# Graph attention layer with sparse neighbour lists and a dense fallback

A Trainium2 kernel in raw Bass, and a series of changes to it. Each change is traced through the code, then its result is given.

The nodes are processed in four chunks: the sync engine loads `x` and `adj`, the vector engine makes layer-norm statistics and adds biases, the scalar engine normalises rows, and the tensor engine transposes and projects them. `find_edges` turns each tile of `adj` into a row of zeros and ones in the eight-row `edges` ring; `make_keys` packs four such rows into keys in PSUM, from which the vector engine picks candidates and lists the edges. Nodes are then ranked into slots, gpsimd gathers their rows, and `finish` runs attention and the MLP. `tally` checks that every edge was listed, and a flag selects a dense path otherwise. The buffer `arena` is shared between phases, and explicit semaphores order all engines.

## The inputs

The reference program's inputs, by name, type and shape:

~~~text
x: float32 [2048, 256]
adj: int32 [2048, 2048]
nodemask: int32 [2048]
L0_gnn_h_target: float32 [2048, 256]
L0_gnn_ln1_scale: float32 [256]
L0_gnn_ln1_bias: float32 [256]
L0_gnn_Wq: float32 [256, 256]
L0_gnn_bq: float32 [256]
L0_gnn_Wk: float32 [256, 256]
L0_gnn_bk: float32 [256]
L0_gnn_Wv: float32 [256, 256]
L0_gnn_bv: float32 [256]
L0_gnn_Wo: float32 [256, 256]
L0_gnn_bo: float32 [256]
L0_gnn_ln2_scale: float32 [256]
L0_gnn_ln2_bias: float32 [256]
L0_gnn_W1: float32 [256, 1024]
L0_gnn_W2: float32 [1024, 256]
~~~

## The kernel

This version passes the check below. Parts that the changes do not touch are left out, as marked.

~~~python
from contextlib import ExitStack
import concourse.bass as bass
from concourse import mybir
ALU = mybir.AluOpType
ACT = mybir.ActivationFunctionType
AX = mybir.AxisListType
F32 = mybir.dt.float32
F16 = mybir.dt.float16
BF16 = mybir.dt.bfloat16
I32 = mybir.dt.int32
U32 = mybir.dt.uint32
P = 128
EPS = 1e-5
NEG = -1e30
LOWEST = -3.0e38
ds = bass.ds
def graph_attention(nc, x, adj, nodemask, h_target, ln1_scale, ln1_bias, Wq, bq, Wk, bk, Wv, bv, Wo, bo,
                    ln2_scale, ln2_bias, W1, W2, out):
    N, D = x.shape
    H = 8
    HD = D // H
    DF = W1.shape[1]
    TILES = N // P
    DK = D // P
    FK = DF // P
    CH = 512
    CT = CH // P
    CHUNKS = N // CH
    Q_SCALE = 1.0 / float(HD) ** 0.5
    KV = 2 * D
    TAB = 3 * D
    SLOTS = [16, 8, 7, 6, 5, 5, 5, 4, 4, 4, 3, 3, 3, 2, 2, 2]
    CLASSES = [9, 8, 7, 6, 5, 4, 3, 2]
    NCLS = len(CLASSES)
    ROOM = [P * sum(s >= d for s in SLOTS) for d in CLASSES]
    ORDER = list(range(TILES - 1, -1, -1))
    PICKS = 16
    EXT = 2 + PICKS
    COLS = sum(2 + s for s in SLOTS)
    col_of = [sum(2 + s for s in SLOTS[:i]) for i in range(TILES)]
    QUARTERS = 4
    QT = TILES // QUARTERS
    UB = 4
    CW = P // UB
    SEG = 128
    SEGS = N // SEG
    KEY = 4096
    STEEP = 1.0e7
    CELLS = QUARTERS * UB
    AR = 4
    ER = 8
    TR = 9
    CR = 3
    YR = 2
    LEAD = 3
    PIECE = 5
    FIRST_ROWS, STEP_ROWS = 15, 6.5
    RING = 62
    HALF = N // 2
    HPG = 4
    GROUPS = H // HPG
    LR = 4
    DENSE_UNITS = TILES * H
    ctx = ExitStack()
    with ctx:
        def sb(name, shape, dt=F32):
            return ctx.enter_context(nc.sbuf_tensor(name, shape, dt))
        def sem(name):
            return ctx.enter_context(nc.semaphore(name))
        kv_dram = nc.dram_tensor("kv_scratch", (N + 1, KV), F32).ap()
        tab_dram = nc.dram_tensor("tab_scratch", (N, TAB), F32).ap()
        ctx_dram = nc.dram_tensor("ctx_scratch", (N, D), F32).ap()
# ... lines 73 to 130 left out
        h2_t = sb("h2_t", [P, 2, DK, P])
        gelu_t = sb("gelu_t", [P, 2, FK, P])
        y_sum = sb("y_sum", [P, 2, D])
        y_out = sb("y_out", [P, YR, D])
        stats_late = sb("stats_late", [P, 2, 6])
        moments_late = sb("moments_late", [P, 2, 2, 2])
        var_late = sb("var_late", [P, 2, 2])
        rstd_late = sb("rstd_late", [P, 2, 2])
        shift_late = sb("shift_late", [P, 2, 2])
        bits = gelu_t[:, 1, 0:FK // 2, :].bitcast(I32)
        vals = gelu_t[:, 1, FK // 2:FK, :]
        arena = sb("arena", [P, RING * KV])
        adj_sb = arena[:, 0:AR * N].bitcast(I32).rearrange("p (r n) -> p r n", r=AR)
        at = AR * N
        edges = arena[:, at:at + ER * N // 2].bitcast(BF16).rearrange("p (r n) -> p r n", r=ER)
        at += ER * N // 2
        row_number = arena[0:1, at - 2 * N:at].bitcast(I32).rearrange("p (r n) -> p r n", r=2)
        bias_part = tab[0:1, :, :].rearrange("p r n -> p (r n)")[:, N // 2:N // 2 + KV // 2].bitcast(BF16)
        tok = arena[:, at:at + 4 * CT * D].rearrange("p (s r c d) -> p s r c d", s=2, r=2, c=CT)
        hi_hot = arena[:, at:at + CELLS * TILES].rearrange("p (c n) -> p c n", c=CELLS)
        lo_hot = arena[:, at + 256:at + 256 + CELLS * P // 2].bitcast(F16).rearrange("p (c n) -> p c n", c=CELLS)
        spread = arena[:, at + 1280:at + 1280 + CELLS * COLS // 2].bitcast(F16).rearrange("p (c n) -> p c n", c=CELLS)
        at += 4 * CT * D
        h_t = arena[:, at:at + 4 * DK * CH].rearrange("p (s r k n) -> p s r k n", s=2, r=2, k=DK)
        at += 4 * DK * CH
        wkv = arena[:, at:at + DK * KV].rearrange("p (k n) -> p k n", k=DK)
        at += DK * KV
        wq_id = arena[:, at:at + DK * KV].rearrange("p (k n) -> p k n", k=DK)
        at += DK * KV
        bkv_bc = arena[:, at:at + KV]
# ... lines 161 to 197 left out
        bank = [ctx.enter_context(nc.psum_tensor(f"bank{i}", [P, CH], F32)) for i in range(4)]
        score = [ctx.enter_context(nc.psum_tensor(f"score{i}", [P, HALF], F32)) for i in range(2)]
# ... lines 200 to 227 left out
        bias_step = sem("bias_step")
        bias_ready = sem("bias_ready")
        kv_saved = [sem(f"kv_saved{r}") for r in range(CT)]
        qh_saved = [sem(f"qh_saved{r}") for r in range(CT)]
        v_added = sem("v_added")
        mean_projected = sem("mean_projected")
        mean_copied = sem("mean_copied")
        mean_saved = sem("mean_saved")
        edges_ready = sem("edges_ready")
        coded = sem("coded")
        keys_read = sem("keys_read")
        pick_step = sem("pick_step")
        classed = sem("classed")
        class_summed = sem("class_summed")
        class_spread = sem("class_spread")
        rank_summed = sem("rank_summed")
        spread_ready = sem("spread_ready")
        lo_ready = sem("lo_ready")
        placed = sem("placed")
# ... lines 247 to 250 left out
        def pieces_of(m):
            edge = SLOTS[ORDER[m]]
            parts = (edge + PIECE - 1) // PIECE
            return [(edge * k // parts, edge * (k + 1) // parts) for k in range(parts)]
# ... lines 255 to 305 left out
        path_done = sem("path_done")
        lone_waits = {eng.engine: sem(f"lone_waits_{n}") for n, eng in (("sp", nc.sync), ("dve", nc.vector), ("pool", nc.gpsimd))}
        block = ctx.enter_context(nc.Block())
        N_LN = 2
        N_WEIGHTS = 6
        N_LATE = 6
        ENGINES = 5
        QK = N // CH
        def wait_alone(eng, semaphore, value):
            eng.wait_ge(semaphore, value)
            eng.sem_inc(lone_waits[eng.engine], 1)
        def is_last(t):
            return isinstance(t, int) and t == TILES - 1
        def read_flag(eng):
            eng.wait_ge(flag_ready, 1)
            return eng.value_load(dense_flag[0:1, 0:1], min_val=0, max_val=1)
        def edges_free(eng, t):
            if t >= ER:
                eng.wait_ge(coded, QK * (t // QT - ER // QT + 1))
        def pair_of_res(n):
            return n if n < TILES else n + 2
        def pair_of_y(n):
            return pair_of_res(n) + 2
        ring_at, ring_free = [], []
        for m in range(TILES):
            need = SLOTS[ORDER[m]]
            begin = ring_at[-1] + SLOTS[ORDER[m - 1]] if m else 0
            if begin + need > RING:
                begin = 0
# ... lines 335 to 337 left out
        KEYS, VALUES = 0, 1
# ... lines 339 to 343 left out
        def work_in(stretch):
            stage, m, a, b = stretch
            return (0.6 * (b - a) + 0.1 + (0.7 if b == SLOTS[ORDER[m]] else 0.0) if stage == KEYS else
                    0.6 * (b - a) + (0.65 if a == 0 else 0.35))
# ... lines 348 to 359 left out
        def edge_rows(m):
            return kv_ring[:, ring_at[m]:ring_at[m] + SLOTS[ORDER[m]], :]
        def node_of(n):
            if n >= TILES:
                return node[:, n - TILES:n - TILES + 1]
            at = col_of[ORDER[n]] + 1
            return place_value[:, at:at + 1]
        @block.sync
        def _(sp):
            def load_x(s, c):
                src = (x if s == 0 else h_target).rearrange("(c t p) d -> p c t d", p=P, t=CT)
                sp.dma_start(tok[:, s, c % 2, :, :], src[:, c, :, :]).then_inc(x_loaded[s][c % 2], 16)
            def load_adj(t):
                if t >= AR:
                    sp.wait_ge(edges_ready, t - AR + 1)
                sp.dma_start(adj_sb[:, t % AR, :], adj[t * P:(t + 1) * P, :]).then_inc(adj_loaded[t % AR], 16)
            load_x(0, 0)
            for w, a in enumerate((ln1_scale, ln1_bias)):
# ... lines 378 to 414 left out
                def load_q(t, g):
                    sp.dma_start(q_tile[:, g, :], q_t[:, g, ds(t * P, P)]).then_inc(q_stacked[g], 16)
# ... lines 417 to 436 left out
            for r in range(CT):
                sp.wait_ge(kv_saved[r], 16 * CHUNKS)
                sp.wait_ge(qh_saved[r], 16 * CHUNKS)
            sp.wait_ge(x_copied, 16)
            sp.wait_ge(mean_saved, 16)
        @block.gpsimd
        def _(pool):
# ... lines 444 to 471 left out
            for k in range(DK):
                pool.tensor_copy(wq_id[:, k, D + k * P:D + (k + 1) * P], ident[:, :]).then_inc(select_ready, 1)
            pool.memset(ones_bf[:, :], 1.0).then_inc(bias_ready, 1)
            pool.memset(bias_rows[:, :], 0.0).then_inc(bias_step, 1)
            pool.wait_ge(bias_loaded, 32)
            pool.tensor_scalar(bqo[:, 0:D], bqo[:, 0:D], Q_SCALE, None, ALU.mult).then_inc(bias_step, 1)
            for w in range(3):
                pool.wait_ge(bias_step, 2 + 3 * w)
                pool.tensor_copy(bias_part, bqo).then_inc(bias_step, 1)
                pool.wait_ge(bias_step, 3 + 3 * w)
                pool.tensor_tensor(bqo, bqo, bias_part, ALU.subtract).then_inc(bias_step, 1)
                pool.wait_ge(bias_step, 4 + 3 * w)
                pool.tensor_copy(bias_rows[32 * w:32 * w + 1, :], bias_part).then_inc(bias_step, 1)
            pool.wait_ge(bias_step, 11)
            pool.sem_inc(bias_ready, 1)
# ... lines 487 to 497 left out
            pool.wait_ge(const_ready, 2)
            pool.memset(key_rows[64:65, :], float((2 ** UB - 1) * KEY)).then_inc(const_ready, 1)
            pool.wait_ge(const_ready, 3)
            pool.memset(code_weights[:, :], 0.0).then_inc(const_step, 1)
# ... lines 502 to 519 left out
            for k, places_of_class in enumerate(ROOM):
                pool.memset(room[:, k:k + 1], float(places_of_class)).then_inc(const_step, 1)
            pool.wait_ge(const_step, 14 + UB + NCLS)
            pool.sem_inc(const_ready, 1)
# ... lines 524 to 528 left out
            def fetch(m, j):
# ... lines 530 to 533 left out
                if j < 0:
                    if m >= TR:
                        pool.wait_ge(y_sum_ready, m - TR + 1)
                    pool.indirect_dma_start(tab[:, m % TR, :], None, tab_dram[:, :], at).then_inc(gathered[m][piece], 16)
                else:
                    if j == 0 and ring_free[m]:
# ... lines 540 to 542 left out
            def fetch_dense(n):
                t, r = n - TILES, n % TR
                pool.wait_ge(y_sum_ready, n - TR + 1)
                pool.dma_start(tab[:, r, D:TAB], tab_dram[t * P:(t + 1) * P, D:TAB]).then_inc(rows_loaded[r], 16)
            def rsqrt_pair(pair, some):
                pool.wait_ge(centred, pair + 1)
                pool.tensor_tensor(rstd_late[:, pair % 2, some], var_late[:, pair % 2, some], minus_half[:, some],
                                   ALU.pow).then_inc(rstd_late_ready, 1)
# ... lines 551 to 559 left out
            def finish(lo):
                hi = lo + TILES
                for s in range(lo - LEAD, hi + 1):
                    step = s - lo
                    begin = fetched_by[step - 1] if step > -LEAD else 0
                    middle = (begin + fetched_by[step]) // 2 if step > -LEAD else fetched_by[step]
                    if lo == 0:
                        for m, j in rows_to_fetch[begin:middle]:
                            fetch(m, j)
                    else:
                        for n in range(lo if step == -LEAD else s + TR - 1, min(s + TR, hi)):
                            fetch_dense(n)
                    some = slice(0 if s + 1 < hi else 1, 2 if s > lo else 1)
                    if s + 1 >= lo:
                        if s > lo + 1:
                            pool.wait_ge(h2_ready, min(s, hi))
                            pool.wait_ge(y_ready, s - 2)
                        rsqrt_pair(pair_of_res(s + 1) if s + 1 < hi else pair_of_y(s - 1), some)
                    if lo == 0:
                        for m, j in rows_to_fetch[middle:fetched_by[step]]:
                            fetch(m, j)
                    if s > lo:
                        save(s - 1)
                for r in range(YR):
                    pool.wait_ge(y_saved[r], 16 * (hi // YR))
            pool.wait_ge(places_ready, 3)
            pool.wait_ge(coded, QK * QUARTERS)
            pool.wait_ge(projected, 2 * TILES)
            for r in range(CT):
                pool.wait_ge(kv_saved[r], 16 * CHUNKS)
                pool.wait_ge(qh_saved[r], 16 * CHUNKS)
            pool.wait_ge(mean_saved, 16)
            pool.wait_ge(x_copied, 16)
            finish(0)
            pool.sem_inc(late_done, 1)
            flag = read_flag(pool)
            with pool.If(flag == 0):
# ... lines 597 to 601 left out
        def _(pe):
            pe.wait_ge(ident_ready, 1)
            def turn_rows(c, s):
                pe.wait_ge(normed, CT * (2 * c + s + 1))
                for half in range(2):
                    n = 4 * c + 2 * s + half
                    if n >= 2:
                        pe.wait_ge(h_copied, DK * (n - 1))
                    for k in range(DK):
                        for i in range(2):
                            mm = pe.transpose(turn_ps[n % 2][:, (2 * k + i) * P:(2 * k + i + 1) * P],
                                              tok[:, s, c % 2, 2 * half + i, k * P:(k + 1) * P], ident[:, :])
                    mm.then_inc(h_turned, 1)
            def project(c, s):
                weights = wkv if s == 0 else wq_id
                for i in range(CT):
                    n = 2 * CT * c + CT * s + i
                    pe.wait_ge(h_copied, DK * (4 * c + 2 * s + i // 2 + 1))
                    if i >= 2:
                        pe.wait_ge(kv_read if s == 0 else qh_read, CT * c + i - 1)
                    elif s == 1:
                        pe.wait_ge(kv_read, CT * c + i + 3)
                    elif c > 0:
                        pe.wait_ge(qh_read, CT * c + i - 1)
                    if n == CT:
                        pe.wait_ge(small_ready, 2)
                        pe.wait_ge(select_ready, DK)
                        pe.wait_ge(bias_ready, 2)
                    if s == 1:
                        pe.matmul(proj_ps[n % 2], ones_bf[:, :], bias_rows[:, :], start=True, stop=False)
                    for k in range(DK):
                        mm = pe.matmul(proj_ps[n % 2], h_t[:, s, c % 2, k, i * P:(i + 1) * P], weights[:, k, :],
                                       start=(k == 0 and s == 0), stop=(k == DK - 1))
                    mm.then_inc(projected, 1)
            def make_keys(q):
                if q == 0:
                    pe.wait_ge(const_ready, 5)
                pe.wait_ge(edges_ready, QT * (q + 1))
                for n in range(QK):
                    if q > 0:
                        pe.wait_ge(keys_read, QK * (q - 1) + n + 1)
                    pe.matmul(code_ps[n], ones_bf[:, :], key_rows[:, n * CH:(n + 1) * CH], start=True, stop=False,
                              skip_group_check=True)
                    for j in range(QT):
                        mm = pe.matmul(code_ps[n][CW * j:CW * (j + 1), :], code_weights[:, :],
                                       edges[:, (QT * q + j) % ER, n * CH:(n + 1) * CH], start=False, stop=True,
                                       skip_group_check=True)
                    mm.then_inc(coded, 1)
            turn_rows(0, 0)
            turn_rows(0, 1)
            pe.wait_ge(weights_loaded, 16 * N_WEIGHTS)
            for c in range(CHUNKS):
                project(c, 0)
                if c > 0:
                    make_keys(c - 1)
                if c + 1 < CHUNKS:
                    turn_rows(c + 1, 0)
                project(c, 1)
                if c + 1 < CHUNKS:
                    turn_rows(c + 1, 1)
            make_keys(QUARTERS - 1)
            pe.wait_ge(const_ready, 6)
            pe.wait_ge(v_added, TILES)
            pe.wait_ge(kv_read, TILES)
            pe.wait_ge(qh_read, TILES)
            pe.matmul(proj_ps[0][0:CW, 0:D], mean_ones[:, :], v_total[:, :], start=True, stop=True).then_inc(mean_projected, 1)
            classes_flat = in_class[:, :, :].rearrange("p k c -> p (k c)")
            pe.wait_ge(classed, 1)
            pe.wait_ge(h_copied, DK * 4 * CHUNKS)
            pe.matmul(turn_ps[0][:, 0:1], classes_flat, ones_bf[:, 0:1], start=True, stop=True).then_inc(class_summed, 1)
            pe.matmul(turn_ps[1][:, 0:P], below[:, :], classes_flat, start=True, stop=False)
# ... lines 673 to 675 left out
            for c in range(CELLS):
                if c % QT == 0:
                    pe.wait_ge(lo_ready, c // QT + 1)
                mm = pe.matmul(proj_ps[1][:, 0:COLS], lo_hot[:, c, :], spread[:, c, :], start=(c == 0), stop=(c == CELLS - 1))
            mm.then_inc(placed, 1)
# ... lines 681 to 720 left out
            def add_h2(n):
                for k in range(DK):
                    mm = pe.matmul(ff_ps[:, k * P:(k + 1) * P], h2_t[:, n % 2, k, :], ident[:, :], start=False, stop=True,
                                   skip_group_check=True)
                mm.then_inc(ff_ready, 1)
            def finish(lo):
                hi = lo + TILES
                for s in range(lo - LEAD, hi):
                    if s >= lo:
                        mlp_in(s, 0)
                    if lo == 0 and lo <= s + 2 < hi:
                        turn_context(s + 2)
                    if s >= lo:
                        mlp_in(s, 1)
                    if lo <= s + 2 < hi:
                        project_out(s + 2)
                    if s >= lo:
                        mlp_out(s, 0)
                        mlp_out(s, 1)
                    if lo <= s + 1 < hi:
                        turn_h2(s + 1)
                    if s >= lo:
                        add_h2(s)
                pe.wait_ge(ff_ready, hi)
# ... lines 745 to 850 left out
        def _(act):
            def normalise(c, s):
                act.wait_ge(rstd_ready, 2 * c + s + 1)
                for i in range(CT):
                    rows = tok[:, s, c % 2, i, :]
                    act.activation(rows, rows, ACT.Identity, bias=shift[:, s, i:i + 1],
                                   scale=rstd[:, s, i:i + 1]).then_inc(normed, 1)
            def copy_turned(c, s):
                if c >= 2:
                    act.wait_ge(projected, 2 * CT * (c - 2) + CT * (s + 1))
                for half in range(2):
                    n = 4 * c + 2 * s + half
                    act.wait_ge(h_turned, n + 1)
                    for k in range(DK):
                        act.activation(h_t[:, s, c % 2, k, half * 2 * P:(half + 1) * 2 * P],
                                       turn_ps[n % 2][:, 2 * k * P:2 * (k + 1) * P], ACT.Identity,
                                       bias=ln1_col[:, 1, k:k + 1], scale=ln1_col[:, 0, k:k + 1]).then_inc(h_copied, 1)
            def copy_projected(c):
                for i in range(CT):
                    n = 2 * CT * c + CT + i
                    act.wait_ge(projected, n + 1)
                    if c > 0:
                        act.wait_ge(qh_saved[i], 16 * c)
                    act.copy(qh_out[:, i, :], proj_ps[n % 2]).then_inc(qh_read, 1)
            def save_rows(c, s):
                for i in range(CT):
                    t = CT * c + i
                    act.wait_ge(kv_read if s == 0 else qh_read, t + 1)
                    if s == 0:
                        act.dma_start(kv_dram[1 + t * P:1 + (t + 1) * P, :], kv_out[:, i, :]).then_inc(kv_saved[i], 16)
                    else:
                        act.dma_start(tab_dram[t * P:(t + 1) * P, 0:KV], qh_out[:, i, :]).then_inc(qh_saved[i], 16)
            def find_edges(t):
                act.wait_ge(adj_loaded[t % AR], 16 * (t // AR + 1))
                edges_free(act, t)
                act.activation(edges[:, t % ER, :], adj_sb[:, t % AR, :], ACT.Relu, bias=1.0, scale=-STEEP,
                               accum_out=tally[:, 0, t:t + 1]).then_inc(edges_ready, 1)
            def load_w(dst, a):
                act.dma_start(dst, a.rearrange("(k p) n -> p k n", p=P)).then_inc(weights_loaded, 16)
            load_w(wkv[:, :, 0:D], Wk)
            load_w(wkv[:, :, D:KV], Wv)
            act.dma_start(node_i[:, :], nodemask.rearrange("(t p) -> p t", p=P),
                          allow_slow_non_contiguous=True).then_inc(weights_loaded, 16)
            load_w(wq_id[:, :, 0:D], Wq)
            for dst, a in ((bqo[:, 0:D], bq), (bqo[:, D:KV], bo)):
                act.dma_start(dst, a.rearrange("(a n) -> a n", a=1)).then_inc(bias_loaded, 16)
            for dst, a in ((bkv_bc[:, 0:D], bk), (bkv_bc[:, D:KV], bv)):
                act.dma_start(dst, a.partition_broadcast(P)).then_inc(weights_loaded, 16)
            for s in range(2):
                normalise(0, s)
            act.wait_ge(ln_loaded, 16 * N_LN)
            for s in range(2):
                copy_turned(0, s)
            for c in range(CHUNKS):
                if c + 1 < CHUNKS:
                    normalise(c + 1, 0)
                    normalise(c + 1, 1)
                find_edges(QT * c)
                if c + 1 < CHUNKS:
                    copy_turned(c + 1, 0)
                save_rows(c, 0)
                find_edges(QT * c + 1)
                copy_projected(c)
                find_edges(QT * c + 2)
                if c + 1 < CHUNKS:
                    copy_turned(c + 1, 1)
                save_rows(c, 1)
                find_edges(QT * c + 3)
            act.wait_ge(const_ready, 6)
            act.wait_ge(mean_projected, 1)
            act.copy(row_zero[:, D:KV], proj_ps[0][0:1, 0:D]).then_inc(mean_copied, 1)
            act.wait_ge(mean_copied, 1)
            act.dma_start(kv_dram[0:1, :], row_zero[:, :]).then_inc(mean_saved, 16)
            def copy_context(n):
                if n >= 2:
                    act.wait_ge(attn_ready, n - 1)
                if n < TILES:
                    act.wait_ge(ctxt_turned, n + 1)
                    act.copy(ctx_t[:, n % 2, :, :].rearrange("p k n -> p (k n)"), ctxt_ps[:, 0:D]).then_inc(ctxt_copied, 1)
                else:
                    t = n - TILES
                    act.copy(ctx_t[:, n % 2, :, :], q_t[:, :, t * P:(t + 1) * P]).then_inc(ctxt_copied, 1)
            def exponential(m):
                act.wait_ge(shifted, m + 1)
                part = logits[:, m % 3, 0:SLOTS[ORDER[m]], :]
                act.activation(part, part, ACT.Exp).then_inc(exp_done, 1)
            def gelu(n, half):
                act.wait_ge(hidden_ready, 2 * n + half + 1)
                if n >= 2:
                    act.wait_ge(ff_ready, n - 1)
                act.activation(gelu_t[:, n % 2, 4 * half:4 * half + 4, :].rearrange("p a b -> p (a b)"),
                               hid_ps[2 * (n % 2) + half], ACT.Gelu_apprx_tanh).then_inc(gelu_ready, 1)
            def normalise_res(n):
# ... lines 944 to 947 left out
                act.activation(h2[:, n % 2, :], res[:, n % 2, :], ACT.Identity, bias=shift_late[:, pair % 2, 0:1],
                               scale=rstd_late[:, pair % 2, 0:1]).then_inc(h2_ready, 1)
            def normalise_y(n):
                pair = pair_of_y(n)
# ... lines 952 to 954 left out
                act.activation(y_out[:, n % YR, :], y_sum[:, n % 2, :], ACT.Identity, bias=shift_late[:, pair % 2, 1:2],
                               scale=rstd_late[:, pair % 2, 1:2]).then_inc(y_ready, 1)
            def copy_h2(n):
                act.wait_ge(h2_turned, n + 1)
                if n >= 2:
                    act.wait_ge(ff_ready, n - 1)
                for k in range(DK):
                    act.activation(h2_t[:, n % 2, k, :], h2t_ps[:, k * P:(k + 1) * P], ACT.Identity,
                                   bias=ln2_col[:, 1, k:k + 1], scale=ln2_col[:, 0, k:k + 1]).then_inc(h2_copied, 1)
            def finish(lo):
                hi = lo + TILES
                for s in range(lo - LEAD, hi + 1):
                    if lo <= s + 2 < hi:
                        copy_context(s + 2)
                    if lo <= s < hi:
                        gelu(s, 0)
                        gelu(s, 1)
                    if lo == 0:
                        for stage, m, _, b in edge_work[s]:
                            if stage == KEYS and b == SLOTS[ORDER[m]]:
                                exponential(m)
                    if lo <= s + 1 < hi:
                        normalise_res(s + 1)
                    if s > lo:
                        normalise_y(s - 1)
                    if lo <= s + 1 < hi:
                        copy_h2(s + 1)
                act.wait_ge(y_ready, hi)
            finish(0)
            act.sem_inc(late_done, 1)
            flag = read_flag(act)
            with act.If(flag == 0):
                act.sem_inc(path_done, 1)
            with act.Else():
                for s in range(2):
                    for t in range(TILES):
                        for k in range(DK):
                            act.wait_ge(kt_turned, (s * TILES + t) * DK + k + 1)
                            act.copy((kt_all if s == 0 else q_t)[:, k, t * P:(t + 1) * P],
                                     banks[k][:, 0:P]).then_inc(kt_copied, 1)
                def dense_exponential(t, h, first):
# ... lines 996 to 998 left out
                    act.activation(dense_logits[:, h % LR, :], dense_logits[:, h % LR, :], ACT.Exp, bias=negmax[:, h:h + 1],
                                   scale=1.0, accum_out=sums[:, h:h + 1]).then_inc(probs_ready, 1)
                def copy_quarter(t, h, q, free):
                    u = t * H + h
                    act.wait_ge(quarter_turned, QUARTERS * u + q + 1)
                    if q == 0 and not free:
                        act.wait_ge(ctx_done, u - 1)
                    act.copy(probs_t[:, h % 2, 4 * q:4 * q + 4, :].rearrange("p a b -> p (a b)"),
                             turned[q % 2][:, :]).then_inc(copied_act, 1)
                def copy_ctx(n, units, first):
                    act.wait_ge(ctx_done, units)
                    if not first:
                        act.wait_ge(ctx_back, n)
                    act.copy(ctx_part, ctx_ps[:, :]).then_inc(ctx_copied, 1)
# ... lines 1013 to 1038 left out
        def _(dve):
            dve.wait_ge(ident_ready, 1)
            def row_stats(c, s):
                dve.wait_ge(x_loaded[s][c % 2], 16 * (c // 2 + 1))
                for i in range(CT):
                    dve.bn_stats(stats[:, s, i, :], tok[:, s, c % 2, i, :]).then_inc(stat_step, 1)
            def row_moments(c, s):
                base = 2 * CT * (2 * c + s)
                dve.wait_ge(stat_step, base + CT)
                for i in range(CT):
                    dve.bn_aggr(moments[:, s, i, :], stats[:, s, i, :]).then_inc(stat_step, 1)
                dve.wait_ge(stat_step, base + 2 * CT)
                if c > 0:
                    dve.wait_ge(rstd_ready, 2 * c + s - 1)
                dve.tensor_scalar(var_eps[:, s, :], moments[:, s, :, 1], EPS, None, ALU.add).then_inc(var_ready, 1)
                dve.tensor_scalar(minus_mean[:, s, :], moments[:, s, :, 0], -1.0, None, ALU.mult).then_inc(var_ready, 1)
            def add_bias(c, i):
                n, t = 2 * CT * c + i, CT * c + i
                dve.wait_ge(projected, n + 1)
                if c > 0:
                    dve.wait_ge(kv_saved[i], 16 * c)
                    dve.wait_ge(v_added, t - CT + 1)
                dve.scalar_tensor_tensor(out=kv_out[:, i, :], in0=proj_ps[n % 2], scalar=node[:, t:t + 1],
                                         in1=bkv_bc, op0=ALU.mult, op1=ALU.add).then_inc(kv_read, 1)
            def pick_bank(q, n):
                dve.wait_ge(coded, QK * q + n + 1)
                for g in range(CH // SEG):
                    at = 8 * (CH // SEG * n + g)
                    pick = dve.max(cand[:, q % 2, at:at + 8], code_ps[n][:, g * SEG:(g + 1) * SEG])
                pick.then_inc(keys_read, 1)
            PER_LIST = 2 + UB + 1 + 3 * UB
            def split_keys(q):
                base = PER_LIST * q
                dve.wait_ge(keys_read, QK * (q + 1))
                dve.tensor_copy(cand_i[:, :], cand[:, q % 2, :]).then_inc(pick_step, 1)
                dve.wait_ge(pick_step, base + 1)
                dve.tensor_scalar(cand_source[:, :], cand_i[:, :], KEY - 1, None, ALU.bitwise_and).then_inc(pick_step, 1)
                for b in range(UB):
                    dve.tensor_scalar(bits[:, b, :], cand_i[:, :], KEY.bit_length() - 1 + b, 1, ALU.logical_shift_right,
                                      ALU.bitwise_and).then_inc(pick_step, 1)
                dve.wait_ge(pick_step, base + 2 + UB)
                dve.tensor_tensor(vals[:, :, :], bits[:, :, :],
                                  cand_source[:, :].rearrange("p (a n) -> p a n", a=1).to_broadcast([P, UB, SEGS * 8]),
                                  ALU.mult).then_inc(pick_step, 1)
# ... lines 1083 to 1099 left out
            dve.wait_ge(weights_loaded, 16 * N_WEIGHTS)
            dve.tensor_scalar(node[:, :], node_i[:, :], 1.0, None, ALU.is_equal).then_inc(small_ready, 1)
            dve.tensor_scalar(wq_id[:, :, 0:D], wq_id[:, :, 0:D], Q_SCALE, None, ALU.mult).then_inc(small_ready, 1)
            dve.wait_ge(small_ready, 2)
            for c in range(CHUNKS):
                more = 1 < c + 1 < CHUNKS
# ... lines 1106 to 1108 left out
                add_bias(c, 1)
                if more:
                    row_moments(c + 1, 0)
                add_bias(c, 2)
                if more:
                    row_stats(c + 1, 1)
                add_bias(c, 3)
                if more:
                    row_moments(c + 1, 1)
                if c == 1:
                    dve.wait_ge(const_ready, 6)
                    dve.wait_ge(late_loaded, 16 * 3)
                    dve.tensor_copy(ext[:, :, 0], target_number[:, :]).then_inc(small_ready, 1)
                    dve.tensor_scalar(ext[:, :, 1], node_target[:, :, :].rearrange("p q b -> p (q b)"), 1.0, None,
                                      ALU.is_equal).then_inc(small_ready, 1)
                if c > 0:
                    for n in range(QK):
                        pick_bank(c - 1, n)
                if c > 0:
                    split_keys(c - 1)
                if c > 0:
                    list_edges(c - 1)
            last = QUARTERS - 1
            for n in range(QK):
                pick_bank(last, n)
            split_keys(last)
            list_edges(last)
# ... lines 1136 to 1139 left out
            dve.wait_ge(pick_step, listed + 1)
            dve.tensor_reduce(tally[:, 1, :], found[:, :, :], AX.X, ALU.add).then_inc(pick_step, 1)
            dve.wait_ge(pick_step, listed + 2)
            dve.tensor_scalar(capped[:, :], tally[:, 1, :], float(CLASSES[0]), float(CLASSES[-1]), ALU.min,
                              ALU.max).then_inc(pick_step, 1)
            dve.wait_ge(pick_step, listed + 3)
            dve.tensor_tensor(in_class[:, :, :],
                              capped[:, :].rearrange("p (a c) -> p a c", a=1).to_broadcast([P, NCLS, CELLS]),
                              classes[:, :].rearrange("p (k a) -> p k a", a=1).to_broadcast([P, NCLS, CELLS]),
                              ALU.is_equal).then_inc(classed, 1)
            dve.wait_ge(class_summed, 1)
            dve.tensor_copy(class_total[:, :], turn_ps[0][:, 0:1].to_broadcast([P, P])).then_inc(class_spread, 1)
# ... lines 1152 to 1165 left out
            dve.tensor_tensor(hi_hot[:, :, :],
                              rank_hi[:, :].rearrange("p (c a) -> p c a", a=1).to_broadcast([P, CELLS, TILES]),
                              numbers[:, 0:TILES].rearrange("p (a n) -> p a n", a=1).to_broadcast([P, CELLS, TILES]),
                              ALU.is_equal).then_inc(pick_step, 1)
            def spread_class(first, tiles):
                wide = 2 + SLOTS[first]
# ... lines 1172 to 1177 left out
            for d in sorted(set(SLOTS), reverse=True):
                spread_class(SLOTS.index(d), SLOTS.count(d))
            for g in range(CELLS // QT):
                some = slice(QT * g, QT * (g + 1))
                dve.tensor_tensor(lo_hot[:, some, :],
                                  rank_lo[:, some].rearrange("p (c a) -> p c a", a=1).to_broadcast([P, QT, P]),
                                  numbers[:, :].rearrange("p (a n) -> p a n", a=1).to_broadcast([P, QT, P]),
                                  ALU.is_equal).then_inc(lo_ready, 1)
            dve.wait_ge(placed, 1)
            dve.tensor_scalar(places[:, :], proj_ps[1][:, 0:COLS], float(N), None, ALU.min).then_inc(places_ready, 1)
            dve.tensor_scalar(place_mask[:, :], proj_ps[1][:, 0:COLS], 0.0, NEG, ALU.is_equal, ALU.mult).then_inc(places_ready, 1)
            dve.tensor_copy(place_value[:, :], proj_ps[1][:, 0:COLS]).then_inc(places_ready, 1)
            base = listed + 10
            dve.wait_ge(edges_ready, TILES)
            dve.tensor_reduce(tally_row[:, :], tally[:, :, :], AX.XY, ALU.add).then_inc(tally_ready, 1)
            dve.tensor_reduce(faults[:, 0:1], crowded[:, 0:NCLS - 1], AX.X, ALU.max).then_inc(pick_step, 1)
            dve.wait_ge(tally_turned, 1)
            dve.tensor_reduce(edge_total[:, :], turn_ps[0][0:1, 0:P], AX.X, ALU.add).then_inc(pick_step, 1)
            dve.wait_ge(pick_step, base + 2)
            dve.tensor_scalar(faults[:, 1:2], edge_total[:, :], float(N * N), None, ALU.not_equal).then_inc(pick_step, 1)
            dve.wait_ge(pick_step, base + 3)
            dve.tensor_reduce(dense_flag[:, :], faults[:, :], AX.X, ALU.max).then_inc(flag_ready, 1)
            dve.wait_ge(places_ready, 3)
            scored = weighed = 0
            def weigh_keys(m, a, b):
# ... lines 1203 to 1268 left out
            def weigh_edges(some):
                for stage, m, a, b in some:
                    if stage == KEYS:
                        weigh_keys(m, a, b)
                    else:
                        weigh_values(m, a, b)
            def add_target(n):
# ... lines 1276 to 1278 left out
                if n >= 2:
                    dve.wait_ge(h2_ready, n - 1)
                dve.tensor_tensor(res[:, n % 2, :], attn_ps[:, 0:D], tab[:, n % TR, D:2 * D], ALU.add).then_inc(res_ready, 1)
            def add_x(n):
                dve.wait_ge(ff_ready, n + 1)
                if n >= 2:
                    dve.wait_ge(y_ready, n - 1)
                dve.scalar_tensor_tensor(out=y_sum[:, n % 2, :], in0=ff_ps[:, 0:D], scalar=node_of(n),
                                         in1=tab[:, n % TR, 2 * D:TAB], op0=ALU.mult, op1=ALU.add).then_inc(y_sum_ready, 1)
            def pair_stats(pair, n_res, n_y):
                r = pair % 2
# ... lines 1290 to 1307 left out
            def pair_shift(pair, some):
                r = pair % 2
                dve.wait_ge(rstd_late_ready, pair + 1)
                dve.scalar_tensor_tensor(out=shift_late[:, r, some], in0=moments_late[:, r, some, 0], scalar=-1.0,
                                         in1=rstd_late[:, r, some], op0=ALU.mult, op1=ALU.mult).then_inc(shift_late_ready, 1)
            def finish(lo):
                hi = lo + TILES
                for s in range(lo - LEAD, hi + 1):
                    edges_now = edge_work[s - lo] if lo == 0 else []
                    weigh_edges(edges_now[:len(edges_now) // 2])
                    if s > lo:
                        add_x(s - 1)
                    n_res = s + 1 if lo <= s + 1 < hi else None
                    n_y = s - 1 if s > lo else None
                    pair = pair_of_res(s + 1) if s + 1 < hi else pair_of_y(s - 1)
                    if n_res is not None:
                        add_target(n_res)
                    if s + 1 >= lo:
                        pair_stats(pair, n_res, n_y)
                    weigh_edges(edges_now[len(edges_now) // 2:])
                    if s + 1 >= lo:
                        pair_shift(pair, slice(0 if s + 1 < hi else 1, 2 if s > lo else 1))
                dve.wait_ge(shift_late_ready, pair_of_y(hi - 1) + 1)
# ... lines 1331 to 1335 left out
            with dve.Else():
                def make_mask(t, first):
                    dve.wait_ge(adj_again, 16 * (t + 1))
                    if not first:
                        dve.wait_ge(masked, 2 * t * H)
                    dve.tensor_scalar(mask_sb, adj_tile, 0.0, NEG, ALU.is_equal, ALU.mult).then_inc(mask_ready, 1)
                    dve.wait_ge(mask_ready, t + 1)
                def mask_half(t, h, half, free):
                    u = t * H + h
                    if half == 0 and not free:
                        dve.wait_ge(quarter_turned, QUARTERS * (u - LR + 1))
                    if half == 1:
                        dve.wait_ge(masked, 2 * u + 1)
# ... lines 1349 to 1353 left out
                def negate(t, h):
                    dve.wait_ge(masked, 2 * (t * H + h) + 2)
                    dve.tensor_scalar(negmax[:, h:h + 1], rowmax[:, h, 1:2], -1.0, None, ALU.mult).then_inc(negmax_ready, 1)
                def copy_quarter(t, h, q, free):
                    u = t * H + h
                    dve.wait_ge(quarter_turned, QUARTERS * u + q + 1)
                    if q == 1 and not free:
                        dve.wait_ge(ctx_done, u - 1)
                    dve.tensor_copy(probs_t[:, h % 2, 4 * q:4 * q + 4, :].rearrange("p a b -> p (a b)"),
                                    turned[q % 2][:, :]).then_inc(copied_dve, 1)
                def normalise(n, g, saved):
                    if saved is not None:
                        dve.wait_ge(ctx_saved, saved)
                    dve.wait_ge(ctx_back, n + 1)
                    dve.tensor_reduce(ctx_sum[:, :, :], back_ps[:, :].rearrange("p (h j d) -> p h d j", h=HPG, j=HPG), AX.X,
                                      ALU.add).then_inc(ctx_step, 1)
                    dve.reciprocal(recip[:, :], sums[:, g * HPG:(g + 1) * HPG]).then_inc(ctx_step, 1)
                    dve.wait_ge(ctx_step, 2 * n + 2)
                    for i in range(HPG):
                        last = dve.tensor_scalar(ctx_norm[:, (g * HPG + i) * HD:(g * HPG + i + 1) * HD], ctx_sum[:, i, :],
                                                 recip[:, i:i + 1], None, ALU.mult)
                    last.then_inc(ctx_ready, 1)
# ... lines 1376 to 1409 left out
_INS = ["x", "adj", "nodemask", "L0_gnn_h_target", "L0_gnn_ln1_scale", "L0_gnn_ln1_bias", "L0_gnn_Wq", "L0_gnn_bq",
        "L0_gnn_Wk", "L0_gnn_bk", "L0_gnn_Wv", "L0_gnn_bv", "L0_gnn_Wo", "L0_gnn_bo", "L0_gnn_ln2_scale",
        "L0_gnn_ln2_bias", "L0_gnn_W1", "L0_gnn_W2"]
def kernel(**inputs):
# ... lines 1414 to 1419 left out
    for name in _INS:
        a = _np.ascontiguousarray(inputs[name])
        arrays[f"in_{name}_dram"] = a
        args.append(nc.dram_tensor(f"in_{name}_dram", a.shape, _mybir.dt.from_np(a.dtype), kind="ExternalInput").ap())
    shape = inputs["x"].shape
    args.append(nc.dram_tensor("out_0_dram", shape, _mybir.dt.float32, kind="ExternalOutput").ap())
# ... lines 1426 to 1429 left out
~~~

## The check

Each version is built for the chip and then run in the instruction-level simulator with its race detector on. The run must end, and the outputs must be finite and agree with the reference within bounds. A version can fail by a data race (a PSUM bank conflict among them), a semaphore race, a deadlock, NaN or inf, wrong values, a read of memory that it has not written, or a refusal by the build. The simulator fills memory that was never written with NaN and refuses most reads of bytes that still belong to an earlier tile.

## Change 1, to the kernel above

This one passes the check and is taken as given; a later change starts from it.

~~~diff
--- before.py
+++ after.py
@@ -45,7 +45,7 @@
     SEG = 128
     SEGS = N // SEG
     KEY = 4096
-    STEEP = 1.0e7
+    STEEP = 1000.0
     CELLS = QUARTERS * UB
     AR = 4
     ER = 8
@@ -623,10 +623,6 @@
                         pe.wait_ge(kv_read, CT * c + i + 3)
                     elif c > 0:
                         pe.wait_ge(qh_read, CT * c + i - 1)
-                    if n == CT:
-                        pe.wait_ge(small_ready, 2)
-                        pe.wait_ge(select_ready, DK)
-                        pe.wait_ge(bias_ready, 2)
                     if s == 1:
                         pe.matmul(proj_ps[n % 2], ones_bf[:, :], bias_rows[:, :], start=True, stop=False)
                     for k in range(DK):
@@ -650,6 +646,9 @@
             turn_rows(0, 0)
             turn_rows(0, 1)
             pe.wait_ge(weights_loaded, 16 * N_WEIGHTS)
+            pe.wait_ge(small_ready, 2)
+            pe.wait_ge(select_ready, DK)
+            pe.wait_ge(bias_ready, 2)
             for c in range(CHUNKS):
                 project(c, 0)
                 if c > 0:
@@ -883,7 +882,7 @@
             def find_edges(t):
                 act.wait_ge(adj_loaded[t % AR], 16 * (t // AR + 1))
                 edges_free(act, t)
-                act.activation(edges[:, t % ER, :], adj_sb[:, t % AR, :], ACT.Relu, bias=1.0, scale=-STEEP,
+                act.activation(edges[:, t % ER, :], adj_sb[:, t % AR, :], ACT.Exp, bias=0.0, scale=-STEEP,
                                accum_out=tally[:, 0, t:t + 1]).then_inc(edges_ready, 1)
             def load_w(dst, a):
                 act.dma_start(dst, a.rearrange("(k p) n -> p k n", p=P)).then_inc(weights_loaded, 16)
@@ -1115,7 +1114,7 @@
                 add_bias(c, 3)
                 if more:
                     row_moments(c + 1, 1)
-                if c == 1:
+                if c == 0:
                     dve.wait_ge(const_ready, 6)
                     dve.wait_ge(late_loaded, 16 * 3)
                     dve.tensor_copy(ext[:, :, 0], target_number[:, :]).then_inc(small_ready, 1)
~~~

## Change 2, to the kernel above

This one passes the check and is taken as given; some later changes start from it.

~~~diff
--- before.py
+++ after.py
@@ -45,7 +45,6 @@
     SEG = 128
     SEGS = N // SEG
     KEY = 4096
-    STEEP = 1.0e7
     CELLS = QUARTERS * UB
     AR = 4
     ER = 8
@@ -139,6 +138,7 @@
         shift_late = sb("shift_late", [P, 2, 2])
         bits = gelu_t[:, 1, 0:FK // 2, :].bitcast(I32)
         vals = gelu_t[:, 1, FK // 2:FK, :]
+        no_use = gelu_t[:, 0, :, :].rearrange("p a b -> p (a b)").bitcast(BF16)
         arena = sb("arena", [P, RING * KV])
         adj_sb = arena[:, 0:AR * N].bitcast(I32).rearrange("p (r n) -> p r n", r=AR)
         at = AR * N
@@ -234,6 +234,7 @@
         mean_copied = sem("mean_copied")
         mean_saved = sem("mean_saved")
         edges_ready = sem("edges_ready")
+        counted = sem("counted")
         coded = sem("coded")
         keys_read = sem("keys_read")
         pick_step = sem("pick_step")
@@ -322,6 +323,7 @@
         def edges_free(eng, t):
             if t >= ER:
                 eng.wait_ge(coded, QK * (t // QT - ER // QT + 1))
+                eng.wait_ge(counted, t - ER + 1)
         def pair_of_res(n):
             return n if n < TILES else n + 2
         def pair_of_y(n):
@@ -584,6 +586,7 @@
                     pool.wait_ge(y_saved[r], 16 * (hi // YR))
             pool.wait_ge(places_ready, 3)
             pool.wait_ge(coded, QK * QUARTERS)
+            pool.wait_ge(counted, TILES)
             pool.wait_ge(projected, 2 * TILES)
             for r in range(CT):
                 pool.wait_ge(kv_saved[r], 16 * CHUNKS)
@@ -880,11 +883,13 @@
                         act.dma_start(kv_dram[1 + t * P:1 + (t + 1) * P, :], kv_out[:, i, :]).then_inc(kv_saved[i], 16)
                     else:
                         act.dma_start(tab_dram[t * P:(t + 1) * P, 0:KV], qh_out[:, i, :]).then_inc(qh_saved[i], 16)
-            def find_edges(t):
-                act.wait_ge(adj_loaded[t % AR], 16 * (t // AR + 1))
-                edges_free(act, t)
-                act.activation(edges[:, t % ER, :], adj_sb[:, t % AR, :], ACT.Relu, bias=1.0, scale=-STEEP,
-                               accum_out=tally[:, 0, t:t + 1]).then_inc(edges_ready, 1)
+            def count(q):
+                for t in range(QT * q, QT * (q + 1)):
+                    act.wait_ge(edges_ready, t + 1)
+                    if t > 0:
+                        act.wait_ge(counted, t)
+                    act.activation(no_use, edges[:, t % ER, :], ACT.Identity, bias=0.0, scale=1.0,
+                                   accum_out=tally[:, 0, t:t + 1]).then_inc(counted, 1)
             def load_w(dst, a):
                 act.dma_start(dst, a.rearrange("(k p) n -> p k n", p=P)).then_inc(weights_loaded, 16)
             load_w(wkv[:, :, 0:D], Wk)
@@ -905,22 +910,20 @@
                 if c + 1 < CHUNKS:
                     normalise(c + 1, 0)
                     normalise(c + 1, 1)
-                find_edges(QT * c)
-                if c + 1 < CHUNKS:
                     copy_turned(c + 1, 0)
                 save_rows(c, 0)
-                find_edges(QT * c + 1)
                 copy_projected(c)
-                find_edges(QT * c + 2)
                 if c + 1 < CHUNKS:
                     copy_turned(c + 1, 1)
                 save_rows(c, 1)
-                find_edges(QT * c + 3)
+                if c > 0:
+                    count(c - 1)
             act.wait_ge(const_ready, 6)
             act.wait_ge(mean_projected, 1)
             act.copy(row_zero[:, D:KV], proj_ps[0][0:1, 0:D]).then_inc(mean_copied, 1)
             act.wait_ge(mean_copied, 1)
             act.dma_start(kv_dram[0:1, :], row_zero[:, :]).then_inc(mean_saved, 16)
+            count(QUARTERS - 1)
             def copy_context(n):
                 if n >= 2:
                     act.wait_ge(attn_ready, n - 1)
@@ -980,6 +983,7 @@
                     if lo <= s + 1 < hi:
                         copy_h2(s + 1)
                 act.wait_ge(y_ready, hi)
+            act.wait_ge(counted, TILES)
             finish(0)
             act.sem_inc(late_done, 1)
             flag = read_flag(act)
@@ -1060,6 +1064,10 @@
                     dve.wait_ge(v_added, t - CT + 1)
                 dve.scalar_tensor_tensor(out=kv_out[:, i, :], in0=proj_ps[n % 2], scalar=node[:, t:t + 1],
                                          in1=bkv_bc, op0=ALU.mult, op1=ALU.add).then_inc(kv_read, 1)
+            def find_edges(t):
+                dve.wait_ge(adj_loaded[t % AR], 16 * (t // AR + 1))
+                edges_free(dve, t)
+                dve.tensor_scalar(edges[:, t % ER, :], adj_sb[:, t % AR, :], 0.0, None, ALU.is_equal).then_inc(edges_ready, 1)
             def pick_bank(q, n):
                 dve.wait_ge(coded, QK * q + n + 1)
                 for g in range(CH // SEG):
@@ -1121,9 +1129,16 @@
                     dve.tensor_copy(ext[:, :, 0], target_number[:, :]).then_inc(small_ready, 1)
                     dve.tensor_scalar(ext[:, :, 1], node_target[:, :, :].rearrange("p q b -> p (q b)"), 1.0, None,
                                       ALU.is_equal).then_inc(small_ready, 1)
+                find_edges(QT * c)
+                find_edges(QT * c + 1)
                 if c > 0:
-                    for n in range(QK):
-                        pick_bank(c - 1, n)
+                    pick_bank(c - 1, 0)
+                    pick_bank(c - 1, 1)
+                find_edges(QT * c + 2)
+                if c > 0:
+                    pick_bank(c - 1, 2)
+                    pick_bank(c - 1, 3)
+                find_edges(QT * c + 3)
                 if c > 0:
                     split_keys(c - 1)
                 if c > 0:
@@ -1184,11 +1199,11 @@
                                   numbers[:, :].rearrange("p (a n) -> p a n", a=1).to_broadcast([P, QT, P]),
                                   ALU.is_equal).then_inc(lo_ready, 1)
             dve.wait_ge(placed, 1)
-            dve.tensor_scalar(places[:, :], proj_ps[1][:, 0:COLS], float(N), None, ALU.min).then_inc(places_ready, 1)
+            dve.tensor_copy(places[:, :], proj_ps[1][:, 0:COLS]).then_inc(places_ready, 1)
             dve.tensor_scalar(place_mask[:, :], proj_ps[1][:, 0:COLS], 0.0, NEG, ALU.is_equal, ALU.mult).then_inc(places_ready, 1)
             dve.tensor_copy(place_value[:, :], proj_ps[1][:, 0:COLS]).then_inc(places_ready, 1)
             base = listed + 10
-            dve.wait_ge(edges_ready, TILES)
+            dve.wait_ge(counted, TILES)
             dve.tensor_reduce(tally_row[:, :], tally[:, :, :], AX.XY, ALU.add).then_inc(tally_ready, 1)
             dve.tensor_reduce(faults[:, 0:1], crowded[:, 0:NCLS - 1], AX.X, ALU.max).then_inc(pick_step, 1)
             dve.wait_ge(tally_turned, 1)
~~~

## Change 3, on top of change 1

~~~diff
--- before.py
+++ after.py
@@ -45,7 +45,7 @@
     SEG = 128
     SEGS = N // SEG
     KEY = 4096
-    STEEP = 1000.0
+    STEEP = 1.0e7
     CELLS = QUARTERS * UB
     AR = 4
     ER = 8
@@ -882,7 +882,7 @@
             def find_edges(t):
                 act.wait_ge(adj_loaded[t % AR], 16 * (t // AR + 1))
                 edges_free(act, t)
-                act.activation(edges[:, t % ER, :], adj_sb[:, t % AR, :], ACT.Exp, bias=0.0, scale=-STEEP,
+                act.activation(edges[:, t % ER, :], adj_sb[:, t % AR, :], ACT.Relu, bias=1.0, scale=-STEEP,
                                accum_out=tally[:, 0, t:t + 1]).then_inc(edges_ready, 1)
             def load_w(dst, a):
                 act.dma_start(dst, a.rearrange("(k p) n -> p k n", p=P)).then_inc(weights_loaded, 16)
@@ -1114,7 +1114,7 @@
                 add_bias(c, 3)
                 if more:
                     row_moments(c + 1, 1)
-                if c == 0:
+                if c == 1:
                     dve.wait_ge(const_ready, 6)
                     dve.wait_ge(late_loaded, 16 * 3)
                     dve.tensor_copy(ext[:, :, 0], target_number[:, :]).then_inc(small_ready, 1)
~~~

The change returns `find_edges` to `ACT.Relu` with the larger `STEEP` and the `ext` writes to chunk 1, keeping the three tensor-engine waits ahead of the chunk loop. Two things are to be checked: whether `small_ready`, `select_ready` and `bias_ready` can reach their counts before `project(0, 0)` runs, and whether the `ext` block's two columns are written before `spread_class` reads them.

`small_ready` gets its first two increments from the `node` and `wq_id` operations, which the vector engine issues after `weights_loaded` 96 and before its chunk loop. Its first wait on `projected` is in `add_bias`, inside that loop. `project(0, 0)` needs this progress in any case: at `i = 2` it waits for `kv_read` 1. On gpsimd, two copies raise `select_ready` to `DK` = 2, the `ones_bf` memset and the closing `sem_inc` raise `bias_ready` to 2, and the waits between them are on its own `bias_step`, running 1 to 11, and on `bias_loaded` 32. Those two loads are queued before the scalar engine's first wait. `project` raises only `projected`, for which gpsimd waits just before `finish(0)`, so no circle forms.

`list_edges(c - 1)` runs under `if c > 0`, first in chunk 1, and the `ext` block stands above it in that iteration; `spread_class`, which reads the block's two columns, is called after the chunk loop. Between the block and `list_edges(0)` come 16 `dve.max` operations and `split_keys(0)`. The vector engine's program is again that of the kernel above, which passes, so `ext` is complete when it is read.

Verdict: it passes the check.

Result: the version passed the check.

## Change 4, on top of change 2

~~~diff
--- before.py
+++ after.py
@@ -145,7 +145,7 @@
         edges = arena[:, at:at + ER * N // 2].bitcast(BF16).rearrange("p (r n) -> p r n", r=ER)
         at += ER * N // 2
         row_number = arena[0:1, at - 2 * N:at].bitcast(I32).rearrange("p (r n) -> p r n", r=2)
-        bias_part = tab[0:1, :, :].rearrange("p r n -> p (r n)")[:, N // 2:N // 2 + KV // 2].bitcast(BF16)
+        bias_part = arena[0:1, at - 4 * N:at - 4 * N + KV // 2].bitcast(BF16)
         tok = arena[:, at:at + 4 * CT * D].rearrange("p (s r c d) -> p s r c d", s=2, r=2, c=CT)
         hi_hot = arena[:, at:at + CELLS * TILES].rearrange("p (c n) -> p c n", c=CELLS)
         lo_hot = arena[:, at + 256:at + 256 + CELLS * P // 2].bitcast(F16).rearrange("p (c n) -> p c n", c=CELLS)
@@ -627,7 +627,6 @@
                     elif c > 0:
                         pe.wait_ge(qh_read, CT * c + i - 1)
                     if n == CT:
-                        pe.wait_ge(small_ready, 2)
                         pe.wait_ge(select_ready, DK)
                         pe.wait_ge(bias_ready, 2)
                     if s == 1:
@@ -653,6 +652,7 @@
             turn_rows(0, 0)
             turn_rows(0, 1)
             pe.wait_ge(weights_loaded, 16 * N_WEIGHTS)
+            pe.wait_ge(small_ready, 2)
             for c in range(CHUNKS):
                 project(c, 0)
                 if c > 0:
~~~

The change places `bias_part` at the start of the `edges` region of `arena` and moves the tensor engine's `small_ready` wait ahead of the chunk loop. Two things are to be checked: whether `small_ready` can reach 2 before `project(0, 0)` runs, and whether the vector engine's `find_edges(0)` is ordered after the last gpsimd access to `bias_part`.

The vector engine raises `small_ready` twice, by the `node` and `wq_id` operations, after `weights_loaded` and ahead of its chunk loop. Its first wait on `projected` comes inside that loop, so the tensor engine's moved wait is met.

With `at = AR * N + ER * N // 2` = 8N, the new `bias_part` starts at word 4N of partition 0, the first word of `edges` row 0. Gpsimd writes and reads it through three rounds; the third `pool.tensor_copy(bias_rows[32 * w:32 * w + 1, :], bias_part)` takes `bias_step` to 11. The second increment of `bias_ready` and the closing one of `const_ready` come after it. The tensor engine waits for `bias_ready` at `n == CT`, after all of `project(0, 0)`, so of the `projected` values only 5 and above carry that order.

In chunk 0 the vector engine has waited for `projected` 1 to 4 in `add_bias(0, i)`, and its `const_ready` wait stands under `c == 1`. `find_edges(0)` adds `adj_loaded[0]` at 16, from a load that needs no wait for `t < AR`, and `edges_free` does nothing for `t < ER`. It can therefore overwrite `bias_part` while gpsimd is still copying it into `bias_rows`: a write against an unordered read.

Verdict: it fails with a data race.

Result: the version failed with a data race.

~~~text
RaceCondition: Single-core race (core 0)
WRITE(arena) without proper synchronization with prior op READ(arena) which is Pool instruction #27, but this WRITE is only synchronized with Pool instructions through #12.
Prior Instruction I-245 :  PL TensorCopy wait:S[bias_step]>=10 out=[dt.bfloat16@bias_rows_set+32768:[[512, 1], [1, 512]]] in=[dt.bfloat16@arena_set+16384:[[63488, 1], [1, 512]]]  update:S[bias_step]++1
Current Instruction I-5567 : DVE TensorScalarPtr wait:S[adj_loaded0]>=16 out=[dt.bfloat16@arena_set+16384:[[63488, 128], [1, 2048]]] in=[dt.int32@arena_set:[[31744, 128], [1, 2048]], 0] op0=AluOpType.is_equal reverse0=False op1=AluOpType.bypass reverse1=False apply_transpose=False is_tensor_scalar_addr=False is_scalar_tensor_tensor=False is_tensor_tensor_scan=False negate_second_output=False  update:S[edges_ready]++1
~~~

## Change 5, on top of change 2

~~~diff
--- before.py
+++ after.py
@@ -323,7 +323,6 @@
         def edges_free(eng, t):
             if t >= ER:
                 eng.wait_ge(coded, QK * (t // QT - ER // QT + 1))
-                eng.wait_ge(counted, t - ER + 1)
         def pair_of_res(n):
             return n if n < TILES else n + 2
         def pair_of_y(n):
@@ -586,7 +585,6 @@
                     pool.wait_ge(y_saved[r], 16 * (hi // YR))
             pool.wait_ge(places_ready, 3)
             pool.wait_ge(coded, QK * QUARTERS)
-            pool.wait_ge(counted, TILES)
             pool.wait_ge(projected, 2 * TILES)
             for r in range(CT):
                 pool.wait_ge(kv_saved[r], 16 * CHUNKS)
@@ -627,7 +625,6 @@
                     elif c > 0:
                         pe.wait_ge(qh_read, CT * c + i - 1)
                     if n == CT:
-                        pe.wait_ge(small_ready, 2)
                         pe.wait_ge(select_ready, DK)
                         pe.wait_ge(bias_ready, 2)
                     if s == 1:
@@ -653,6 +650,7 @@
             turn_rows(0, 0)
             turn_rows(0, 1)
             pe.wait_ge(weights_loaded, 16 * N_WEIGHTS)
+            pe.wait_ge(small_ready, 2)
             for c in range(CHUNKS):
                 project(c, 0)
                 if c > 0:
~~~

The change removes the `counted` waits from `edges_free` and from the gpsimd code before `finish(0)`, and moves the tensor engine's `small_ready` wait ahead of the chunk loop. Two things are to be checked: whether `count` has read each `edges` row before `find_edges` rewrites it, and whether all `count` reads of `edges` precede the gathers that reuse `arena`.

`edges` has `ER` = 8 rows, so `find_edges(8)`, on the vector engine in chunk 2, writes row 0, which `count(0)` reads on the scalar engine at the end of chunk 1. With `edges_free` cut down, that write waits for `adj_loaded[0]` and `coded` 4, and `make_keys(0)` on the tensor engine supplies `coded`. The `projected` values behind `add_bias(2, i)` carry the scalar engine's progress up to `qh_read` 8, the end of `copy_projected(1)`. After it still come `copy_turned(2, 1)`, `save_rows(1, 1)` and only then `count(0)`. The vector engine can overwrite row 0 before its read.

Before `finish(0)` gpsimd now waits for `places_ready`, `coded`, `projected`, the saves and `x_copied`. `places_ready` reaches 3 ahead of the vector engine's own `counted` wait, and the `mean_saved` DMA is issued ahead of `count(QUARTERS - 1)`. None of these orders the last reads of `edges` against the gathers, a possible second fault that depends on the fetch order in lines left out. The first is met earlier, in chunk 2, long before any gather. The `small_ready` wait is harmless: both increments precede the vector engine's chunk loop.

Verdict: it fails with a data race.

Result: the version failed with a data race.

~~~text
RaceCondition: Single-core race (core 0)
WRITE(arena) without proper synchronization with prior op READ(arena) which is Activation instruction #81, but this WRITE is only synchronized with Activation instructions through #72.
Prior Instruction I-4260 : ACT Activation wait:S[edges_ready]>=1 out=[dt.bfloat16@gelu_t_set:[[4096, 128], [1, 2048]], dt.float32@tally_set:[[32, 128], [1, 1]]] in=[dt.bfloat16@arena_set+16384:[[63488, 128], [1, 2048]], 0, 1, 0] func=ActivationFunctionType.Identity  update:S[counted]++1
[cut]
~~~
